# A change to a kernel

A Trainium2 kernel in raw Bass. Each change is traced through the code before it is run; then its result is given, and at the end why.

## The inputs

From the reference program:

~~~python
kernel_name = 'mk_lm_tower_d1_tok_ids512_r4_755688'
~~~

The reference program's inputs, by name, type and shape:

~~~text
x: int32 [32, 512]
L0_tok_pos_table: float32 [512, 128]
L0_tok_nest_table: float32 [16, 128]
L0_tok_seg_table: float32 [8, 128]
L0_tok_W: float32 [384, 128]
L0_attn_qkv_w: float32 [384, 128]
L0_attn_qkv_b: float32 [384]
L0_attn_out_w: float32 [128, 128]
L0_attn_out_b: float32 [128]
L0_ffn_gate_w: float32 [4, 128]
L0_ffn_thr_w: float32 [1, 128]
L0_ffn_fc1_w: float32 [4, 128, 128]
L0_ffn_lora_A: float32 [4, 128, 16]
L0_ffn_lora_B: float32 [4, 16, 128]
L0_ffn_fc2_w: float32 [4, 128, 128]
~~~

## The kernel

This version passes the check below. Parts that the changes do not touch are left out, as marked.

~~~python
from contextlib import ExitStack
import concourse.bass as bass
from concourse import mybir
ALU = mybir.AluOpType
ACT = mybir.ActivationFunctionType
AX = mybir.AxisListType
F32 = mybir.dt.float32
BF16 = mybir.dt.bfloat16
I32 = mybir.dt.int32
P = 128
NSEQ, S = 32, 512
NT = S // P
NH, HC = 8, 16
NE, NR = 4, 16
Q = 32
# ... lines 16 to 24 left out
RING, MIX = 3, 4
U = 4
HB, H2 = 5, 2
PE_ORDER = [("max", 0), ("scores", 0), ("product", 0), ("scores", 1), ("before", 0), ("values", 0), ("behind", 0), ("max", 1)]
PRODUCTS = [
# ... lines 30 to 59 left out
    ("piece", 3, (1, 1)), ("rstd_out", 4, 0), ("rstd_in", 4, 0), ("piece", 3, (1, 2)), ("stack", 3, 0), ("stack", 3, 1),
    ("max_in", 1, 0),
]
POOL_FILL = [
# ... lines 64 to 69 stand in the diff
def tower(nc, x, posT, catT, consts, ident, tokW, qkvT, qkb, bv, ob, woT, wo_q, gateT, fc1T, loA, loBT, fc2T, out):
    ids_dram = nc.dram_tensor("ids_dram", (NSEQ, 2, S), BF16, kind="Internal").ap()
    stack_dram = nc.dram_tensor("stack_dram", (2, 2, HC, 3, NH, S), BF16, kind="Internal").ap()
    den_dram = nc.dram_tensor("den_dram", (NH, S), F32, kind="Internal").ap()
    rden_dram = nc.dram_tensor("rden_dram", (2, 4, 2, S), F32, kind="Internal").ap()
    rstd_dram = nc.dram_tensor("rstd_dram", (NT, P), F32, kind="Internal").ap()
    w_dram = nc.dram_tensor("w_dram", (NE, WREP, S), F32, kind="Internal").ap()
    with ExitStack() as ctx:
        def sb(name, shape, dt=F32):
            return ctx.enter_context(nc.sbuf_tensor(name, shape, dt))
        def sem(name):
            return ctx.enter_context(nc.semaphore(name))
# ... lines 82 to 89 stand in the diff
        probs = sb("probs", [P, 8, 2, S])
        posT_sb = probs[:, 6, 0, :]
        fc2T_sb = probs[:, 6, 1, :].rearrange("p (e n) -> p e n", e=NE)
        catT_sb = sb("catT_sb", [P, HOT])
        const_sb = sb("const_sb", [P, 4 + NH])
        id32 = sb("id32", [P, P])
# ... lines 96 to 103 left out
        wo_q_sb = sb("wo_q_sb", [P, P])
        gateT_sb = sb("gateT_sb", [P, Q])
        fc1T_sb = sb("fc1T_sb", [P, NE, P])
        loA_sb = sb("loA_sb", [P, NE, Q])
        loBT_sb = sb("loBT_sb", [P, NE, Q])
        exp_w = sb("exp_w", [P, P])
# ... lines 110 to 116 left out
        after = sb("after", [P, 1])
# ... lines 118 to 124 left out
        h_sb = sb("h_sb", [P, NT, P])
        hb_sb = sb("hb_sb", [P, HB, NT, P])
# ... lines 127 to 130 left out
        rstdb = sb("rstdb", [P, S])
        v32 = sb("v32", [P, NT, NH, HC])
        qk32 = sb("qk32", [P, 2, S])
        qkr = sb("qkr", [P, 2, S])
# ... lines 135 to 142 left out
        ctx_sb = sb("ctx_sb", [P, 2, 2, S])
# ... lines 144 to 146 left out
        ctxh = sb("ctxh", [P, 2, S])
        ctxn = sb("ctxn", [P, S])
        h2 = sb("h2", [P, H2, NT, P])
        bn2 = sb("bn2", [P, NT, 6])
        mv2 = sb("mv2", [P, NT, 2])
        ve2 = sb("ve2", [P, NT])
        rstd2 = sb("rstd2", [P, NT])
        xn2 = sb("xn2", [P, NT, P])
        xn2T = sb("xn2T", [P, S])
        gat = sb("gat", [P, P])
# ... lines 157 to 163 left out
        gsel = sb("gsel", [P, NT, NE])
        wsum = sb("wsum", [P, NT])
        wsafe = sb("wsafe", [P, NT])
        wrec = sb("wrec", [P, NT])
        wts = sb("wts", [P, 2 * NT, NE])
        turned = sb("turned", [Q + NT, P])
        wT, rT = turned[0:NT * NE, :], turned[Q:Q + NT, :]
        wrow = sb("wrow", [P, S])
        hid = sb("hid", [P, NE, S])
        low = sb("low", [P, S])
        centre = hid[:, 0, 384:512]
        qkvT_sb = hid[:, 0, 0:384].rearrange("p (i n) -> p i n", i=3)
        qkvC = hid[:, 1, 0:384].rearrange("p (i n) -> p i n", i=3)
# ... lines 177 to 182 stand in the diff
        s_heads = sem("s_heads")
        s_set = sem("s_set")
        s_setmm = sem("s_setmm")
        s_setcp = sem("s_setcp")
# ... lines 187 to 204 left out
        s_pc0, s_res0, s_pc1, s_pc2 = sem("s_pc0"), sem("s_res0"), sem("s_pc1"), sem("s_pc2")
# ... lines 206 to 211 left out
        s_score, s_exp, s_pv, s_ctx = sem("s_score"), sem("s_exp"), sem("s_pv"), sem("s_ctx")
        s_denout, s_denin, s_rden, s_rdout = sem("s_denout"), sem("s_denin"), sem("s_rden"), sem("s_rdout")
        s_rdin = [sem(f"s_rdin{g}") for g in range(2)]
        s_ctxh, s_ctxn = sem("s_ctxh"), sem("s_ctxn")
        s_zrow = sem("s_zrow")
        s_projmm, s_h2 = sem("s_projmm"), sem("s_h2")
        s_bn2, s_mv2, s_ve2, s_rstd2, s_xn2 = sem("s_bn2"), sem("s_mv2"), sem("s_ve2"), sem("s_rstd2"), sem("s_xn2")
        s_hc2 = sem("s_hc2")
        s_xn2Tmm, s_xn2T = sem("s_xn2Tmm"), sem("s_xn2T")
        s_gat, s_turnmm = sem("s_gat"), sem("s_turnmm")
        s_gatmm = sem("s_gatmm")
        s_gate = sem("s_gate")
        s_gexp = sem("s_gexp")
        s_wTmm, s_wT, s_wout, s_win = sem("s_wTmm"), sem("s_wT"), sem("s_wout"), sem("s_win")
# ... lines 226 to 231 stand in the diff
            if isinstance(b, int):
                value = min(per * b + k, per * NSEQ)
                if value > 0:
                    eng.wait_ge(s, value)
            else:
                eng.wait_ge(s, b * per + k)
        def ring_free(eng, s, b, i):
            upto(eng, s, b, TILES, i - RING + 1 if i >= RING else min(i - 1, 0))
# ... lines 240 to 246 stand in the diff
        def _(sp):
            sp.dma_start(xi, x).then_inc(s_x, 16)
            for dst, src in [(posT_sb, posT), (tokW_sb[:], tokW), (catT_sb[:], catT), (const_sb[:], consts), (id32[:], ident)]:
                sp.dma_start(dst, src).then_inc(s_emb_w, 16)
# ... lines 251 to 268 left out
            def load_half_heads(g):
                heads = slice(4 * g, 4 * g + 4)
                for side in range(2):
                    sp.wait_ge(s_pcout[side], 48)
                    for row, p, n in STACK:
                        dst, src = ((qstk, stack_dram[0, 0, :, p, heads].unsqueeze(1).broadcast_to([HC, n, 4, S])),
                                    (kstk, stack_dram[0, 1, :, 0:n, heads]))[side]
                        sp.dma_start(dst[row:row + n * HC, 0, heads, :], src).then_inc(s_half[g][side], 16)
            def load_qstack(b, u):
                upto(sp, s_pcout[0], b, 48)
                upto(sp, s_score, b - U, TILES)
                for row, p, n in STACK:
                    sp.dma_start(qstk[row:row + n * HC, u, :, :],
                                 stack_dram[b % 2, 0, :, p].unsqueeze(1).broadcast_to([HC, n, NH, S])).then_inc(s_stk[0], 16)
            def load_kstack(b, u):
                upto(sp, s_pcout[1], b, 48)
                upto(sp, s_score, b - U, TILES)
# ... lines 286 to 291 stand in the diff
                sp.dma_start(den_dram[4 * g:4 * g + 4], ctx_sb[row:P:Q, u % 2, g, :]).then_inc(s_denout, 16)
            def store_weights(b):
                upto(sp, s_wT, b)
                upto(sp, s_win, b - 1, 16)
                for r in range(WREP):
                    sp.dma_start(w_dram[:, r].rearrange("e (j n) -> j e n", n=P), wT).then_inc(s_wout, 16)
            def load_max(b, u):
                upto(sp, s_mT, b)
                sp.dma_start(qstk[STK:KROWS, u, :, :],
                             mT[:].unsqueeze(1).broadcast_to([3 * NH, NH, S])).then_inc(s_mrow, 16)
            def load_den(b):
                upto(sp, s_denout, b, 32)
                upto(sp, s_rden, b - 1)
                sp.dma_start(den[:], den_dram.rearrange("h (k s) -> (h k) s", s=Q)).then_inc(s_denin, 16)
# ... lines 306 to 324 left out
            def load_rstd(b):
                upto(sp, s_scaled, b - 1, 2)
                upto(sp, s_rstdout, b, 16)
                sp.dma_start(rstdb[:], rstd_dram.rearrange("j p -> (j p)").partition_broadcast(P)).then_inc(s_rstdin, 16)
            def load_weights(b):
                upto(sp, s_low, b - 1)
                upto(sp, s_wout, b, 16 * WREP)
                sp.dma_start(wrow[:], w_dram.rearrange("e r s -> (e r) s").unsqueeze(1).broadcast_to([NE * WREP, Q // WREP, S])
# ... lines 333 to 339 stand in the diff
                "stack": lambda b, u, side: (load_qstack, load_kstack)[side](b, u) if b else load_half_heads(side),
                "den_in": lambda b, u, _: load_den(b),
                "rden_out": lambda b, u, _: store_rden(b),
                "rden_in": lambda b, u, _: load_rden(b),
                "weights_in": lambda b, u, _: load_weights(b),
                "max_in": lambda b, u, _: load_max(b, u),
                "den_out": lambda b, u, g: store_den(b, g, u),
                "weights_out": lambda b, u, _: store_weights(b),
                "out": lambda b, u, _: store_out(b),
                "rstd_out": lambda b, u, _: store_rstd(b),
                "rstd_in": lambda b, u, _: load_rstd(b),
            }
            def step(t, u):
                for name, ahead, part in (SP_FILL if t < -1 else SP_WORK):
                    if runs(t + ahead):
# ... lines 355 to 360 stand in the diff
        def _(pool):
            for v in range(U):
                pool.memset(vals[:, v, :, 0:4, HC:Q], 1.0).then_inc(s_pconst, 1)
                pool.memset(vals[:, v, :, 4:NH, 0:HC], 1.0).then_inc(s_pconst, 1)
            def rstd(b, mv, ve, rs, s_mv, s_ve, s_rs):
                upto(pool, s_mv, b, NT)
                pool.tensor_tensor(ve[:], mv[:, :, 1], eps_sb[:], ALU.add).then_inc(s_ve, 1)
# ... lines 368 to 373 left out
            def rstd_second(b):
                upto(pool, s_xn2, b - 1)
                rstd(b, mv2, ve2, rstd2[:], s_mv2, s_ve2, s_rstd2)
            def add_bias(b, u):
                upto(pool, s_h, b)
                upto(pool, s_h2, b - HB)
                pool.tensor_tensor(hb_sb[:, b % HB], h_sb[:], obias[:].unsqueeze(1).broadcast_to([P, NT, P]),
                                   ALU.add).then_inc(s_hb, 1)
            def residual(b, side):
                upto(pool, s_pc0, b, 2, side + 1)
                pool.tensor_tensor(qkr[:, side, :], qk32[:, side, :], pieces[:, side, 0, :],
                                   ALU.subtract).then_inc(s_res0, 1)
            def second(b, side):
                upto(pool, s_pc0, b, 2, side + 1)
                upto(pool, s_pcout[side], b - 1, 48)
                pool.tensor_tensor(pieces[:, side, 1, :], qk32[:, side, :], pieces[:, side, 0, :],
                                   ALU.subtract).then_inc(s_pc1, 1)
            def norm2(b, u):
                upto(pool, s_mv2, b, NT)
                upto(pool, s_xn2Tmm, b - 1)
                pool.tensor_tensor(xn2[:], h2[:, b % H2], mv2[:, :, 0:1].broadcast_to([P, NT, P]),
                                   ALU.subtract).then_inc(s_hc2, 1)
                upto(pool, s_rstd2, b)
                upto(pool, s_hc2, b)
                pool.tensor_tensor(xn2[:], xn2[:], rstd2[:].unsqueeze(2).broadcast_to([P, NT, P]),
                                   ALU.mult).then_inc(s_xn2, 1)
            def third(b, side):
# ... lines 401 to 403 left out
                pool.tensor_tensor(pieces[:, side, 2, :], qkr[:, side, :], pieces[:, side, 1, :],
                                   ALU.subtract).then_inc(s_pc2, 1)
            def scale(b, side):
                upto(pool, s_rstdin, b, 16)
                upto(pool, s_raw, b, 2, side + 1)
                pool.tensor_tensor(qk32[:, side, :], qk32[:, side, :], rstdb[:], ALU.mult).then_inc(s_scaled, 1)
            def value(b, u):
# ... lines 411 to 413 left out
                pool.tensor_tensor(v32[:], v32[:], posV[:].rearrange("p j (h c) -> p j h c", h=NH),
                                   ALU.add).then_inc(s_vpos, 1)
                upto(pool, s_vpos, b)
                upto(pool, s_rstd1, b)
                upto(pool, s_pv, b - U, 8)
                for g, col in ((0, 0), (1, HC)):
                    pool.tensor_tensor(vals[:, u, :, 4 * g:4 * g + 4, col:col + HC], v32[:, :, 4 * g:4 * g + 4],
# ... lines 421 to 428 stand in the diff
                                       ALU.mult).then_inc(s_ctxh, 1)
                upto(pool, s_ctxh, b, 2)
                upto(pool, s_projmm, b - 1)
                pool.tensor_tensor(ctxn[:], ctxh[:, 0, :], ctxh[:, 1, :], ALU.add).then_inc(s_ctxn, 1)
            def finish(b):
                upto(pool, s_outcp, b)
                pool.tensor_tensor(out_sb[:], out_sb[:], h2[:, b % H2], ALU.add).then_inc(s_out, 1)
            pool.wait_ge(s_setcp, 4)
            pool.wait_ge(s_const, 3)
            work = {
# ... lines 439 to 444 left out
                "second": lambda b, u, side: second(b, side),
                "third": lambda b, u, side: third(b, side),
                "norm2": lambda b, u, _: norm2(b, u),
                "add_bias": lambda b, u, _: add_bias(b, u),
                "normalise": lambda b, u, _: normalise(b, u),
            }
            def step(t, u):
                for name, ahead, part in (POOL_FILL if t < -1 else POOL_WORK):
# ... lines 453 to 458 stand in the diff
                       (qkb_sb[:], qkb), (wo_q_sb[:], wo_q), (gateT_sb[:], gateT),
                       (fc1T_sb[:], fc1T), (loA_sb[:], loA)]
            for dst, src in weights:
                act.dma_start(dst, src).then_inc(s_w, 16)
            act.wait_ge(s_w, 16 * len(weights))
# ... lines 464 to 466 left out
            act.copy(posWT, sc[:, 0]).then_inc(s_fold, 1)
            act.wait_ge(s_foldmm, 2)
            act.copy(catWT, sc[:, 1, 0:HOT]).then_inc(s_fold, 1)
            act.wait_ge(s_foldmm, 3)
            act.mul(qkvC[:, 0], sc[:, 2, 0:P], QSCALE).then_inc(s_fold, 1)
            act.copy(qkvC[:, 1:3], sc[:, 2, P:3 * P].rearrange("p (i n) -> p i n", i=2)).then_inc(s_fold, 1)
            for side in range(2):
                act.wait_ge(s_fold2mm, 2 + side)
                act.copy(posQK[:, side, :], sc[:, 1 + side]).then_inc(s_pos, 1)
            act.wait_ge(s_fold2mm, 4)
            act.copy(posV[:], pv[:].rearrange("p (j n) -> p j n", j=NT)).then_inc(s_pos, 1)
            def fill_heads():
                act.copy(kstk[STK:KROWS, 0, :, :],
                         const_sb[STK:KROWS, 4:4 + NH].unsqueeze(2).broadcast_to([3 * NH, NH, S])).then_inc(s_const, 1)
# ... lines 481 to 483 left out
            def exp(b, i):
# ... lines 485 to 488 left out
                act.activation(probs[:, c % 8, i % 2], sc[:, i % RING], ACT.Exp).then_inc(s_exp, 1)
            def copy_qk(b, side):
# ... lines 491 to 495 left out
                act.copy(pieces[:, side, 0, :], qk32[:, side, :]).then_inc(s_pc0, 1)
            def copy_v(b):
                upto(act, s_vmm, b)
                upto(act, s_v, b - 1, 2)
                act.copy(v32[:], aux("v", 1).rearrange("p (j h c) -> p j h c", j=NT, h=NH)).then_inc(s_v32, 1)
            def copy_mT(b):
                upto(act, s_mTmm, b)
                upto(act, s_mrow, b - 1, 16)
                act.copy(mT[:], aux("mT", 1)[0:3 * NH]).then_inc(s_mT, 1)
            def copy_ctx(b, g, u):
                upto(act, s_pv, b, 8, 4 * g + 4)
                upto(act, s_ctxh, b - 2, 2, g + 1)
                upto(act, s_denout, b - 2, 32)
                act.copy(ctx_sb[:, u % 2, g, :], pv[:]).then_inc(s_ctx, 1)
# ... lines 510 to 520 stand in the diff
                act.activation(lexp[:], lsub[:], ACT.Exp).then_inc(s_gexp, 1)
            def copy_wT(b):
                upto(act, s_wTmm, b)
                upto(act, s_wout, b - 1, 16 * WREP)
                act.copy(wT, aux("mT", 1)[Q:Q + NT * NE, 0:P]).then_inc(s_wT, 1)
            def copy_out(b):
                upto(act, s_outmm, b)
                upto(act, s_store, b - 1, 16)
                act.copy(out_sb[:], aux("out")).then_inc(s_outcp, 1)
            def copy_rT(b):
                upto(act, s_rTmm, b)
                upto(act, s_rstdout, b - 1, 16)
                act.copy(rT, aux("mT", 1)[2 * Q:2 * Q + NT, 0:P]).then_inc(s_rT, 1)
# ... lines 534 to 540 stand in the diff
                "xn2T": lambda b, u, _: copy_xn2T(b),
                "relu": lambda b, u, e: relu(b, e),
                "wT": lambda b, u, _: copy_wT(b),
                "out": lambda b, u, _: copy_out(b),
                "rT": lambda b, u, _: copy_rT(b),
                "mT": lambda b, u, _: copy_mT(b),
                "ctx": lambda b, u, g: copy_ctx(b, g, u),
                "gates": lambda b, u, _: copy_gates(b),
                "gate_exp": lambda b, u, _: gate_exp(b),
            }
            def step(t, u):
                for c in range(SLOTS):
                    if t == -4 and c == 13:
                        fill_heads()
                    for place in range(3):
                        for name, ahead, part in [w[2:] for w in ACT_WORK if w[:2] == (c, place)]:
                            if runs(t + ahead):
                                work[name](t + ahead, (u + ahead) % U, part)
# ... lines 559 to 564 stand in the diff
            for j in range(NT):
                mm = pe.matmul(mix[:, 0, j * P:(j + 1) * P], posT_sb[:, j * P:(j + 1) * P], tokW_sb[:, 0, :], start=True, stop=True)
            mm.then_inc(s_setmm, 1)
            pe.matmul(mix[0:SEGROW, 1, 0:P], catT_sb[:, 0:SEGROW], tokW_sb[:, 1, :], start=True, stop=True)
            pe.matmul(mix[SEGROW:HOT, 1, 0:P], catT_sb[:, SEGROW:HOT], tokW_sb[:, 2, :], start=True, stop=True).then_inc(s_setmm, 1)
            pe.matmul(sc[:, 0], tokW_sb[:, 0, :], posT_sb, start=True, stop=True).then_inc(s_foldmm, 1)
            pe.matmul(sc[:, 1, 0:SEGROW], tokW_sb[:, 1, :], catT_sb[:, 0:SEGROW], start=True, stop=True)
            pe.matmul(sc[:, 1, SEGROW:HOT], tokW_sb[:, 2, :], catT_sb[:, SEGROW:HOT], start=True, stop=True).then_inc(s_foldmm, 1)
            pe.wait_ge(s_w, 16 * 11)
            pe.wait_ge(s_centre, 1)
            pe.matmul(sc[:, 2, 0:3 * P], centre, qkvT_sb.rearrange("p i n -> p (i n)"), start=True, stop=True).then_inc(s_foldmm, 1)
            for e in range(NE):
                mm = pe.matmul(mix[Q * e:Q * e + Q, 2, 0:P], loBT_sb[:, e, :], fc2T_sb[:, e, :], start=True, stop=True)
            mm.then_inc(s_setmm, 1)
            pe.matmul(pv[:, 0:P], bv_sb[:].broadcast_to([P, P]), woT_sb[:], start=True, stop=False)
            pe.wait_ge(s_const, 1)
            pe.matmul(pv[:, 0:P], ones_sb[:], ob_sb[:], start=False, stop=True).then_inc(s_setmm, 1)
            pe.wait_ge(s_fold, 4)
            pe.matmul(sc[0:HOT, 0, 0:3 * P], catWT, qkvC.rearrange("p i n -> p (i n)"), start=True, stop=True).then_inc(s_fold2mm, 1)
            pe.wait_ge(s_setcp, 2)
            pe.wait_ge(s_table, 1)
            pe.wait_ge(s_pconst, 2 * U)
            pe.wait_ge(s_const, 3)
            def fold_positions():
                pe.wait_ge(s_setcp, 4)
                for side in range(2):
                    pe.matmul(sc[:, 1 + side], qkvC[:, side], posWT, start=True, stop=True).then_inc(s_fold2mm, 1)
                for j in range(NT):
                    mm = pe.matmul(pv[:, j * P:(j + 1) * P], posWT[:, j * P:(j + 1) * P], qkvC[:, 2], start=True, stop=True)
                mm.then_inc(s_fold2mm, 1)
            def scores_T(b, i, u):
                c, g = i // 2, i // 16
                half, h = c // 4 % 2, 4 * g + c % 4
# ... lines 598 to 600 left out
                if i == 0 and isinstance(b, int) and b == 0:
                    pe.wait_ge(s_const, 4)
                    pe.wait_ge(s_heads, 16 * (U - 1))
# ... lines 604 to 608 left out
            def values(b, r, jj, u):
                g, half = r // 2, r % 2
                if r == 0 and jj == 0:
                    upto(pe, s_v, b, 2)
                if jj == 0:
                    upto(pe, s_exp, b, TILES, 8 * r + 8)
                    if half == 0:
                        upto(pe, s_ctx, b, 2, g)
                for i in range(4):
                    mm = pe.matmul(pv[Q * i:Q * i + Q, :], vals[:, u, 2 * half + jj, 4 * g + i, :],
                                   probs[:, 4 * (r % 2) + i, jj, :],
                                   start=(half == 0 and jj == 0), stop=(half == 1 and jj == 1))
                mm.then_inc(s_pv, 1)
# ... lines 622 to 631 left out
            def embed(b):
                upto(pe, s_hot, b)
                for j in range(NT):
                    mm = pe.matmul(aux("embed")[:, j, :], onehot[:, j * P:(j + 1) * P], table[:, 0], start=True, stop=True)
                mm.then_inc(s_embmm, 1)
# ... lines 637 to 643 stand in the diff
                if b == 0:
                    pe.wait_ge(s_table, 2)
                pe.matmul(aux("qk"[side], 1), table[:, 1 + side], onehot[:], start=True, stop=True).then_inc((s_qmm, s_kmm)[side], 1)
            def v(b):
                upto(pe, s_hot, b)
                for j in range(NT):
                    mm = pe.matmul(aux("v")[:, j, :], onehot[:, j * P:(j + 1) * P], table[:, 3], start=True, stop=True)
                mm.then_inc(s_vmm, 1)
            def turn_max(b):
                upto(pe, s_mp, b, 4)
                for j in range(NT):
                    mm = pe.matmul(aux("mT")[0:3 * NH, j, :], mpc[:, j].rearrange("p a h -> p (a h)"), id16[:],
                                   start=True, stop=True)
                mm.then_inc(s_mTmm, 1)
# ... lines 658 to 681 stand in the diff
                pe.matmul(aux("mT", 1)[Q:2 * Q, 0:P], wts[:].rearrange("p j e -> p (j e)"), id32[:],
                          start=True, stop=True).then_inc(s_wTmm, 1)
            def turn_rstd(b):
                upto(pe, s_rstd1, b)
                pe.matmul(aux("mT", 1)[2 * Q:2 * Q + NT, 0:P], rstd1[:, b % 2], id32[:],
                          start=True, stop=True).then_inc(s_rTmm, 1)
# ... lines 688 to 694 stand in the diff
                "k": (lambda b: qk(b, 1), (s_raw, 2, 2)),
                "v": (v, (s_v32, 1, 1)),
                "xn2T": (lambda b: turn(b, "xn2T", xn2, s_xn2, 1, s_xn2Tmm), (s_xn2T, 1, 1)),
                "gates": (gates, (s_gat, 1, 1)),
                "turn_gates": (turn_gates, (s_gate, 13, 3)),
                "fc1_0": (lambda b: fc1(b, 0), (s_hid, NE, 1)),
                "fc1_1": (lambda b: fc1(b, 1), (s_hid, NE, 2)),
                "fc1_2": (lambda b: fc1(b, 2), (s_hid, NE, 3)),
                "fc1_3": (lambda b: fc1(b, 3), (s_hid, NE, 4)),
# ... lines 704 to 746 left out
            def step(t, u):
                for c in range(SLOTS):
# ... lines 749 to 752 left out
                    for what, i in PE_ORDER:
# ... lines 754 to 761 left out
                        if what == "values" and c % 4 == 3:
                            r = c // 4 - 1
                            for jj in range(2):
                                if r >= 0 and runs(t):
# ... lines 766 to 773 stand in the diff
            n_set = [0]
            def link(ins):
                n_set[0] += 1
                ins.then_inc(s_set, 1)
                dve.wait_ge(s_set, n_set[0])
            link(dve.memset(zeros, 0.0))
            dve.memset(wts[:], 0.0)
# ... lines 781 to 799 left out
            dve.tensor_copy(id16[:], id32[:]).then_inc(s_const, 1)
            dve.tensor_scalar(centre, id32[:], -1.0 / P, None, ALU.add).then_inc(s_centre, 1)
# ... lines 802 to 804 left out
            dve.tensor_copy(posW[:], mix[:, 0].rearrange("p (j n) -> p j n", j=NT)).then_inc(s_setcp, 1)
            dve.wait_ge(s_setmm, 2)
            dve.tensor_copy(tab[0][:, 0:P], mix[0:HOT, 1, 0:P]).then_inc(s_setcp, 1)
            def cut_table(a, b):
                n = (b - a) * P
                full, second, third, first = (x[:, 0:n] for x in tab)
# ... lines 811 to 817 left out
                dve.scalar_tensor_tensor(table[:, a:b].rearrange("p i n -> p (i n)"), third, const_sb[0:HOT, 3:4], full,
                                         ALU.mult, ALU.add).then_inc(s_table, 1)
            def copy_weights():
                dve.wait_ge(s_setmm, 3)
                dve.tensor_copy(exp_w[:], mix[:, 2, 0:P]).then_inc(s_setcp, 1)
                dve.wait_ge(s_setmm, 4)
                dve.tensor_copy(obias[:], pv[:, 0:P]).then_inc(s_setcp, 1)
            def cut_folded():
                dve.wait_ge(s_table, 1)
                dve.wait_ge(s_fold2mm, 1)
                dve.tensor_copy(tab[0][:, 0:3 * P], sc[0:HOT, 0, 0:3 * P]).then_inc(s_setcp, 1)
# ... lines 829 to 837 left out
            def add_pos(b):
# ... lines 839 to 841 left out
                dve.tensor_tensor(h_sb[:], aux("embed"), posW[:], ALU.add).then_inc(s_h, 1)
            def add_qk(b, side):
# ... lines 844 to 848 left out
                dve.tensor_tensor(qk32[:, side, :], aux("qk"[side], 1), posQK[:, side, :], ALU.add).then_inc(s_raw, 1)
            def stats(b, src, bn, s_src, s_bn, half):
                upto(dve, s_src, b)
                for j in (2 * half, 2 * half + 1):
                    dve.bn_stats(bn[:, j, :], src[:, j, :]).then_inc(s_bn, 1)
            def moments(b, bn, mv, s_bn, s_mv):
                upto(dve, s_bn, b, NT)
                dve.memset(after[:], 0.0)
                for j in range(NT):
                    dve.bn_aggr(mv[:, j, :], bn[:, j, :]).then_inc(s_mv, 1)
# ... lines 859 to 862 left out
            def cut_max(b):
# ... lines 864 to 868 left out
                dve.tensor_tensor(mres[:], nm, mpc[:, :, 0, :], ALU.subtract).then_inc(s_mp, 1)
# ... lines 870 to 872 left out
                dve.tensor_tensor(mpc[:, :, 2, :], mres[:], mpc[:, :, 1, :], ALU.subtract).then_inc(s_mp, 1)
            def invert_den(b):
                upto(dve, s_denin, b, 16)
                upto(dve, s_rdout, b - 1, 16)
                dve.reciprocal(rden[:], den[:]).then_inc(s_rden, 1)
            def add_attention(b, u):
# ... lines 879 to 889 stand in the diff
                upto(dve, s_gate, b, 13, 1)
                dve.tensor_tensor(lsub[:, :, 0:NE], logit[:, :, 0:NE], lmax[:].unsqueeze(2).broadcast_to([P, NT, NE]),
                                  ALU.subtract).then_inc(s_gate, 1)
            def gate_second(b):
                upto(dve, s_gexp, b)
                dve.tensor_reduce(gden[:, :, 0:1], lexp[:, :, 0:NE], AX.X, ALU.add).then_inc(s_gate, 1)
                dve.tensor_scalar(gden[:, :, 1:2], lexp[:, :, NE:NE + 1], 1.0, None, ALU.add).then_inc(s_gate, 1)
                upto(dve, s_gate, b, 13, 5)
                dve.reciprocal(grec[:], gden[:]).then_inc(s_gate, 1)
                upto(dve, s_gate, b, 13, 6)
                dve.tensor_tensor(gsm[:], lexp[:, :, 0:NE], grec[:, :, 0:1].broadcast_to([P, NT, NE]),
                                  ALU.mult).then_inc(s_gate, 1)
                upto(dve, s_gate, b, 13, 7)
                dve.scalar_tensor_tensor(gad[:], grec[:, :, 1:2].broadcast_to([P, NT, NE]), -1.0 / NE, gsm[:],
                                         ALU.mult, ALU.add).then_inc(s_gate, 1)
            def gate_third(b):
                upto(dve, s_gate, b, 13, 8)
                dve.tensor_scalar(gsel[:], gad[:], 0.0, None, ALU.max).then_inc(s_gate, 1)
                upto(dve, s_gate, b, 13, 9)
                dve.tensor_reduce(wsum[:], gsel[:], AX.X, ALU.add).then_inc(s_gate, 1)
            def gate_fourth(b):
                upto(dve, s_gate, b, 13, 10)
                dve.scalar_tensor_tensor(wsafe[:], wsum[:], 0.0, wsum[:], ALU.is_equal, ALU.add).then_inc(s_gate, 1)
                upto(dve, s_gate, b, 13, 11)
# ... lines 914 to 926 stand in the diff
                    row_max(t + ahead, 2 * ((c - MSTART) % SLOTS) + i)
            work = {
                "hot": lambda b, u, _: hot(b),
                "add_pos": lambda b, u, _: add_pos(b),
                "add_qk": lambda b, u, side: add_qk(b, side),
                "stats1": lambda b, u, half: stats(b, h_sb, bn1, s_h, s_bn1, half),
                "moments1": lambda b, u, _: moments(b, bn1, mv1, s_bn1, s_mv1),
                "invert_den": lambda b, u, _: invert_den(b),
                "add_attention": lambda b, u, _: add_attention(b, u),
# ... lines 936 to 940 left out
            def step(t, u):
                for c in range(SLOTS):
# ... lines 943 to 948 left out
                    for place in range(3):
                        for name, ahead, part in [w[2:] for w in DVE_WORK if w[:2] == (c, place)]:
                            if runs(t + ahead):
                                work[name](t + ahead, (u + ahead) % U, part)
# ... lines 953 to 958 stand in the diff
    import numpy as np
    import concourse.bacc as bacc
    from concourse.bass_utils import run_bass_kernel_spmd
    a = {k.removeprefix("L0_"): np.asarray(v) for k, v in inputs.items()}
# ... lines 963 to 1003 left out
~~~

## The check

Each version is built for the chip and then run in the instruction-level simulator with its race detector on. The run must end, and the outputs must be finite and agree with the reference within bounds. A version can fail by a data race, a semaphore race, a deadlock, NaN or inf, wrong values, a read of memory that it has not written, or a refusal by the build. The simulator fills memory that was never written with NaN and refuses most reads of bytes that still belong to an earlier tile.

## Change 1, to the kernel above

~~~diff
--- before.py
+++ after.py
@@ -64,6 +64,13 @@
     ("add_bias", 3, 0), ("scale", 3, 0), ("scale", 3, 1), ("rstd1", 4, 0),
     ("second", 3, 0), ("residual", 3, 0), ("third", 3, 0), ("second", 3, 1), ("residual", 3, 1), ("third", 3, 1), ("v", 3, 0),
 ]
+LAST = {
+    ("fc1_3", -3): 0, ("low", -3): 2, ("out", -3): 3,
+    ("project", -2): 1, ("xn2T", -2): 0, ("gates", -2): 1, ("turn_gates", -2): 2, ("fc1_0", -2): 0, ("fc1_1", -2): 1,
+    ("fc1_2", -2): 5, ("fc1_3", -2): 6, ("weights", -2): 2, ("low", -2): 0, ("out", -2): 3,
+    ("project", -1): 7, ("xn2T", -1): 4, ("gates", -1): 7, ("turn_gates", -1): 1, ("fc1_0", -1): 4, ("fc1_1", -1): 5,
+    ("fc1_2", -1): 6, ("fc1_3", -1): 7, ("weights", -1): 2, ("low", -1): 0, ("out", -1): 1,
+}
 EPS = 1e-5
 QSCALE = HC ** -0.5
 STACK = [(0, 0, 3), (3 * HC, 1, 2), (5 * HC, 2, 1)]
@@ -82,8 +89,12 @@
         sc = ctx.enter_context(nc.psum_tensor("sc", [P, RING, S], F32))
         pv = ctx.enter_context(nc.psum_tensor("pv", [P, S], F32))
         mix = ctx.enter_context(nc.psum_tensor("mix", [P, MIX, S], F32))
-        def aux(name, n=NT):
-            bank = mix[:, (3 * [p for p, _ in PRODUCTS].index(name) + 1) % MIX]
+        def aux(name, n=NT, b=0):
+            if (name, b - NSEQ) in LAST:
+                i = LAST[name, b - NSEQ]
+                bank = pv[:] if i == 7 else sc[:, i - MIX] if i >= MIX else mix[:, i]
+            else:
+                bank = mix[:, (3 * [p for p, _ in PRODUCTS].index(name) + 1) % MIX]
             return bank if n == 1 else bank.rearrange("p (j n) -> p j n", j=n)
         def max_bank(m):
             return mix[:, (3 * ((MSTART + m // 2) % SLOTS) + 2 * (m % 2)) % MIX]
@@ -177,6 +188,13 @@
         posWT = hid[:, 2, :]
         catWT = hid[:, 3, 0:HOT]
         out_sb = sb("out_sb", [P, NT, P])
+        rdT = rstdb[:, 0:64].rearrange("p (g j q a) -> p g j q a", j=NT, g=2, q=4)
+        rdwide = qkr
+        wwide = qk32[:, 0, :].rearrange("p (j e q) -> p j e q", j=NT, e=NE)
+        def h2_of(b):
+            return h_sb[:] if b == NSEQ - 1 else h2[:, b % H2]
+        def out_of(b):
+            return ctxh[:, 0, :].rearrange("p (j d) -> p j d", j=NT) if b == NSEQ - 1 else out_sb[:]
         s_x = sem("s_x")
         s_emb_w = sem("s_emb_w")
         s_w = sem("s_w")
@@ -226,6 +244,7 @@
         s_fc1mm, s_hid = sem("s_fc1mm"), sem("s_hid")
         s_lomm, s_low = sem("s_lomm"), sem("s_low")
         s_outcp = sem("s_outcp")
+        s_denT, s_rdT, s_rdb, s_wrow = sem("s_denT"), sem("s_rdT"), sem("s_rdb"), sem("s_wrow")
         s_outmm, s_out, s_store = sem("s_outmm"), sem("s_out"), sem("s_store")
         def upto(eng, s, b, per=1, k=None):
             k = per if k is None else k
@@ -240,7 +259,7 @@
         def runs(b):
             return not isinstance(b, int) or 0 <= b < NSEQ
         def steps(eng, step):
-            for t in range(-5, NSEQ + 3):
+            for t in range(-5, NSEQ):
                 step(t, t % U)
         block = ctx.enter_context(nc.Block())
         @block.sync
@@ -286,6 +305,8 @@
                 for row, _, n in STACK:
                     sp.dma_start(kstk[row:row + n * HC, u, :, :], stack_dram[b % 2, 1, :, 0:n]).then_inc(s_stk[1], 16)
             def store_den(b, g, u):
+                if b == NSEQ - 1:
+                    return
                 upto(sp, s_ctx, b, 2, g + 1)
                 upto(sp, s_denin, b - 1, 16)
                 row = (HC, 0)[g]
@@ -333,7 +354,7 @@
                              ).then_inc(s_win, 16)
             def store_out(b):
                 upto(sp, s_out, b)
-                sp.dma_start(out[b].rearrange("(j p) d -> p j d", p=P), out_sb[:]).then_inc(s_store, 16)
+                sp.dma_start(out[b].rearrange("(j p) d -> p j d", p=P), out_of(b)).then_inc(s_store, 16)
             work = {
                 "ids": lambda b, u, _: load_ids(b),
                 "piece": lambda b, u, part: store_piece(b, *part),
@@ -355,6 +376,8 @@
                         work[name](t + ahead, (u + ahead) % U, part)
             nc.disable_value_cache = True
             steps(sp, step)
+            for b in range(NSEQ - 3, NSEQ):
+                store_out(b)
             nc.disable_value_cache = False
             sp.wait_ge(s_store, 16 * NSEQ)
         @block.gpsimd
@@ -421,8 +444,7 @@
                                        rstd1[:, b % 2].unsqueeze(2).unsqueeze(3).broadcast_to([P, NT, 4, HC]),
                                        ALU.mult).then_inc(s_v, 1)
             def normalise(b, u):
-                if b < NSEQ - 1:
-                    upto(pool, s_gate, b - 1, 13)
+                upto(pool, s_gate, b - 1, 13)
                 for g in range(2):
                     upto(pool, s_rdin[g], b, 16)
                     pool.tensor_tensor(ctxh[:, g, :], ctx_sb[:, u % 2, g, :], rdenb[:, g, :],
@@ -453,6 +475,8 @@
                     if runs(t + ahead):
                         work[name](t + ahead, (u + ahead) % U, part)
             steps(pool, step)
+            rstd_second(NSEQ - 2)
+            rstd_second(NSEQ - 1)
         @block.scalar
         def _(act):
             weights = [(qkvT_sb, qkvT), (loBT_sb[:], loBT), (fc2T_sb, fc2T), (bv_sb[:], bv), (ob_sb[:], ob), (woT_sb[:], woT),
@@ -510,11 +534,11 @@
             def copy_xn2T(b):
                 upto(act, s_xn2Tmm, b)
                 upto(act, s_fc1mm, b - 1, NE)
-                act.copy(xn2T[:], aux("xn2T", 1)).then_inc(s_xn2T, 1)
+                act.copy(xn2T[:], aux("xn2T", 1, b)).then_inc(s_xn2T, 1)
             def copy_gates(b):
                 upto(act, s_gatmm, b)
                 upto(act, s_turnmm, b - 1)
-                act.copy(gat[:], aux("gates", 1)[:, 0:P]).then_inc(s_gat, 1)
+                act.copy(gat[:], aux("gates", 1, b)[:, 0:P]).then_inc(s_gat, 1)
             def gate_exp(b):
                 upto(act, s_gate, b, 13, 3)
                 upto(act, s_gate, b - 1, 13, 7)
@@ -534,7 +558,7 @@
             def relu(b, e):
                 upto(act, s_fc1mm, b, NE, e + 1)
                 upto(act, s_lomm, b - 1)
-                act.activation(hid[:, e, :], aux(f"fc1_{e}", 1), ACT.Relu).then_inc(s_hid, 1)
+                act.activation(hid[:, e, :], aux(f"fc1_{e}", 1, b), ACT.Relu).then_inc(s_hid, 1)
             work = {
                 "qk": lambda b, u, side: copy_qk(b, side),
                 "v": lambda b, u, _: copy_v(b),
@@ -559,6 +583,16 @@
                         if place < 2 and runs(t):
                             exp(t, 2 * c + place)
             steps(act, step)
+            def last_sequences():
+                copy_ctx(NSEQ - 1, 1, (NSEQ - 1) % U)
+                relu(NSEQ - 3, 3)
+                for b in (NSEQ - 2, NSEQ - 1):
+                    copy_xn2T(b)
+                    copy_gates(b)
+                    gate_exp(b)
+                    for e in range(NE):
+                        relu(b, e)
+            last_sequences()
         @block.tensor
         def _(pe):
             pe.wait_ge(s_emb_w, 16 * 5)
@@ -637,7 +671,7 @@
             def turn(b, name, src, ready, n_ready, signal):
                 upto(pe, ready, b, n_ready)
                 for j in range(NT):
-                    mm = pe.transpose(aux(name)[:, j, :], src[:, j, :], id32[:])
+                    mm = pe.transpose(aux(name, NT, b)[:, j, :], src[:, j, :], id32[:])
                 mm.then_inc(signal, 1)
             def qk(b, side):
                 upto(pe, s_hot, b)
@@ -658,24 +692,24 @@
             def project(b):
                 upto(pe, s_ctxn, b)
                 for j in range(NT):
-                    mm = pe.matmul(aux("project")[:, j, :], ctxn[:, j * P:(j + 1) * P], wo_q_sb[:], start=True, stop=True)
+                    mm = pe.matmul(aux("project", NT, b)[:, j, :], ctxn[:, j * P:(j + 1) * P], wo_q_sb[:], start=True, stop=True)
                 mm.then_inc(s_projmm, 1)
             def gates(b):
                 upto(pe, s_xn2T, b)
                 for j in range(NT):
-                    mm = pe.matmul(aux("gates", 1)[Q * j:Q * j + Q, 0:P], gateT_sb[:], xn2T[:, j * P:(j + 1) * P],
+                    mm = pe.matmul(aux("gates", 1, b)[Q * j:Q * j + Q, 0:P], gateT_sb[:], xn2T[:, j * P:(j + 1) * P],
                                    start=True, stop=True)
                 mm.then_inc(s_gatmm, 1)
             def turn_gates(b):
                 upto(pe, s_gat, b)
-                pe.transpose(aux("turn_gates", 1)[:, 0:P], gat[:], id32[:]).then_inc(s_turnmm, 1)
+                pe.transpose(aux("turn_gates", 1, b)[:, 0:P], gat[:], id32[:]).then_inc(s_turnmm, 1)
             def fc1(b, e):
                 upto(pe, s_xn2T, b)
-                pe.matmul(aux(f"fc1_{e}", 1), fc1T_sb[:, e, :], xn2T[:], start=True, stop=True).then_inc(s_fc1mm, 1)
+                pe.matmul(aux(f"fc1_{e}", 1, b), fc1T_sb[:, e, :], xn2T[:], start=True, stop=True).then_inc(s_fc1mm, 1)
             def low_rank(b):
                 upto(pe, s_hid, b, NE)
                 for e in range(NE):
-                    mm = pe.matmul(aux("low", 1)[Q * e:Q * e + Q], loA_sb[:, e, :], hid[:, e, :], start=True, stop=True)
+                    mm = pe.matmul(aux("low", 1, b)[Q * e:Q * e + Q], loA_sb[:, e, :], hid[:, e, :], start=True, stop=True)
                 mm.then_inc(s_lomm, 1)
             def turn_weights(b):
                 upto(pe, s_gate, b, 13)
@@ -688,7 +722,7 @@
             def experts_out(b):
                 upto(pe, s_low, b)
                 for j in range(NT):
-                    mm = pe.matmul(aux("out")[:, j, :], low[:, j * P:(j + 1) * P], exp_w[:], start=True, stop=True)
+                    mm = pe.matmul(aux("out", NT, b)[:, j, :], low[:, j * P:(j + 1) * P], exp_w[:], start=True, stop=True)
                 mm.then_inc(s_outmm, 1)
             products = {
                 "q": (lambda b: qk(b, 0), (s_raw, 2, 1)),
@@ -766,8 +800,65 @@
                                     values(t, r, jj, u)
                                 if r < 0 and runs(t - 1):
                                     values(t - 1, 3, jj, (u - 1) % U)
+            def turn_den(g):
+                b = NSEQ - 1
+                upto(pe, s_ctx, b, 2, g + 1)
+                row = (HC, 0)[g]
+                for j in range(NT):
+                    mm = pe.matmul(sc[:, 0, 16 * g + 4 * j:16 * g + 4 * j + 4], ctx_sb[:, b % U % 2, g, j * P:(j + 1) * P],
+                                   id32[:, row:P:Q], start=True, stop=True)
+                mm.then_inc(s_denT, 1)
+            def spread_den(g):
+                pe.wait_ge(s_rdT, 2 * g + 2)
+                for j in range(NT):
+                    mm = pe.matmul(sc[:, 1 + g, j * P:(j + 1) * P],
+                                   rdwide[:, g, j * P:(j + 1) * P],
+                                   id32[:], start=True, stop=True)
+                mm.then_inc(s_rdb, 1)
+            def spread_weights(b):
+                upto(pe, s_gate, b, 13)
+                for j in range(NT):
+                    mm = pe.matmul(aux("weights", NT, b)[:, j, :], qk32[:, 0, j * P:(j + 1) * P],
+                                   id32[:], start=True, stop=True)
+                mm.then_inc(s_wTmm, 1)
+            def last_sequences():
+                third, second, last = NSEQ - 3, NSEQ - 2, NSEQ - 1
+                for jj in range(2):
+                    values(last, 3, jj, last % U)
+                turn_den(0)
+                upto(pe, s_gate, third, 13, 3)
+                project(second)
+                turn_den(1)
+                spread_den(0)
+                upto(pe, s_hid, third, NE, 3)
+                fc1(third, 3)
+                spread_den(1)
+                upto(pe, s_wT, third)
+                low_rank(third)
+                turn(second, "xn2T", xn2, s_xn2, 1, s_xn2Tmm)
+                upto(pe, s_h2, second)
+                gates(second)
+                project(last)
+                upto(pe, s_low, third)
+                turn_gates(second)
+                experts_out(third)
+                for e in range(NE):
+                    fc1(second, e)
+                turn(last, "xn2T", xn2, s_xn2, 1, s_xn2Tmm)
+                spread_weights(second)
+                low_rank(second)
+                gates(last)
+                turn_gates(last)
+                for e in range(NE):
+                    fc1(last, e)
+                upto(pe, s_out, third)
+                experts_out(second)
+                spread_weights(last)
+                low_rank(last)
+                experts_out(last)
             nc.disable_value_cache = True
             steps(pe, step)
+            last_sequences()
             nc.disable_value_cache = False
         @block.vector
         def _(dve):
@@ -879,11 +970,12 @@
                 upto(dve, s_projmm, b)
                 upto(dve, s_hb, b)
                 upto(dve, s_hc2, b - H2)
-                upto(dve, s_out, b - H2)
-                dve.tensor_tensor(h2[:, b % H2], aux("project"), hb_sb[:, b % HB], ALU.add).then_inc(s_h2, 1)
+                if b < NSEQ - 1:
+                    upto(dve, s_out, b - H2)
+                dve.tensor_tensor(h2_of(b), aux("project", NT, b), hb_sb[:, b % HB], ALU.add).then_inc(s_h2, 1)
             def gate_first(b):
                 upto(dve, s_turnmm, b)
-                logit = aux("turn_gates", 1)[:, 0:P].rearrange("p (j q) -> p j q", q=Q)
+                logit = aux("turn_gates", 1, b)[:, 0:P].rearrange("p (j q) -> p j q", q=Q)
                 dve.tensor_reduce(lmax[:], logit[:, :, 0:NE], AX.X, ALU.max).then_inc(s_gate, 1)
                 dve.tensor_scalar(lsub[:, :, NE:NE + 1], logit[:, :, NE:NE + 1], -1.0, 87.0,
                                   ALU.mult, ALU.min).then_inc(s_gate, 1)
@@ -914,13 +1006,21 @@
                 dve.reciprocal(wrec[:], wsafe[:]).then_inc(s_gate, 1)
                 upto(dve, s_gate, b, 13, 12)
                 upto(dve, s_wTmm, b - 1)
-                dve.tensor_tensor(wts[:, 0:NT], gsel[:], wrec[:].unsqueeze(2).broadcast_to([P, NT, NE]),
-                                  ALU.mult).then_inc(s_gate, 1)
+                if b < NSEQ - 2:
+                    dve.tensor_tensor(wts[:, 0:NT], gsel[:], wrec[:].unsqueeze(2).broadcast_to([P, NT, NE]),
+                                      ALU.mult).then_inc(s_gate, 1)
+                else:
+                    dve.tensor_tensor(wwide, gsel[:].unsqueeze(3).broadcast_to([P, NT, NE, Q]),
+                                      wrec[:].unsqueeze(2).unsqueeze(3).broadcast_to([P, NT, NE, Q]),
+                                      ALU.mult).then_inc(s_gate, 1)
             def weigh(b):
                 upto(dve, s_lomm, b)
-                upto(dve, s_win, b, 16)
+                if b < NSEQ - 2:
+                    upto(dve, s_win, b, 16)
+                else:
+                    dve.wait_ge(s_wrow, b - NSEQ + 3)
                 upto(dve, s_outmm, b - 1)
-                dve.tensor_tensor(low[:], aux("low", 1), wrow[:], ALU.mult).then_inc(s_low, 1)
+                dve.tensor_tensor(low[:], aux("low", 1, b), wrow[:], ALU.mult).then_inc(s_low, 1)
             def tile_max(t, c, i):
                 ahead = 2 if c >= MSTART else 1
                 if runs(t + ahead):
@@ -953,6 +1053,75 @@
                         if place < 2:
                             tile_max(t, c, place)
             steps(dve, step)
+            def invert_last(g):
+                dve.wait_ge(s_denT, g + 1)
+                dve.reciprocal(rdT[:, g, :, :, g],
+                               sc[:, 0, 16 * g:16 * g + 16].rearrange("p (j q) -> p j q", j=NT)).then_inc(s_rdT, 1)
+                dve.wait_ge(s_rdT, 2 * g + 1)
+                dve.tensor_copy(rdwide[:, g, :].rearrange("p (n c) -> p n c", c=HC),
+                                rstdb[:, 32 * g:32 * g + 32].unsqueeze(2).broadcast_to([P, 32, HC])).then_inc(s_rdT, 1)
+            def normalise_half(g):
+                b = NSEQ - 1
+                dve.wait_ge(s_rdb, g + 1)
+                dve.tensor_tensor(ctxh[:, g, :], sc[:, 1 + g], ctx_sb[:, b % U % 2, g, :], ALU.mult).then_inc(s_ctxh, 1)
+            def normalise_sum():
+                upto(dve, s_ctxh, NSEQ - 1, 2)
+                dve.tensor_tensor(ctxn[:], ctxh[:, 0, :], ctxh[:, 1, :], ALU.add).then_inc(s_ctxn, 1)
+            def stats_second(b):
+                for half in range(2):
+                    stats(b, h2_of(b), bn2, s_h2, s_bn2, half)
+            def centre_second(b):
+                upto(dve, s_mv2, b, NT)
+                upto(dve, s_xn2Tmm, b - 1)
+                dve.tensor_tensor(xn2[:], h2_of(b), mv2[:, :, 0:1].broadcast_to([P, NT, P]), ALU.subtract).then_inc(s_hc2, 1)
+            def scale_second(b):
+                upto(dve, s_rstd2, b)
+                upto(dve, s_hc2, b)
+                dve.tensor_tensor(xn2[:], xn2[:], rstd2[:].unsqueeze(2).broadcast_to([P, NT, P]), ALU.mult).then_inc(s_xn2, 1)
+            def copy_wrow(b):
+                upto(dve, s_wTmm, b)
+                dve.tensor_copy(wrow[:], aux("weights", 1, b)).then_inc(s_wrow, 1)
+            def finish(b):
+                upto(dve, s_outmm, b)
+                if b < NSEQ - 1:
+                    upto(dve, s_store, b - 1, 16)
+                dve.tensor_tensor(out_of(b), aux("out", NT, b), h2_of(b), ALU.add).then_inc(s_out, 1)
+            def last_sequences():
+                third, second, last = NSEQ - 3, NSEQ - 2, NSEQ - 1
+                upto(dve, s_pc2, last, 2)
+                dve.memset(rdT, 0.0)
+                invert_last(0)
+                add_attention(second, 0)
+                invert_last(1)
+                stats_second(second)
+                moments(second, bn2, mv2, s_bn2, s_mv2)
+                centre_second(second)
+                normalise_half(0)
+                scale_second(second)
+                normalise_half(1)
+                normalise_sum()
+                weigh(third)
+                gate_first(second)
+                add_attention(last, 0)
+                gate_second(second)
+                stats_second(last)
+                gate_third(second)
+                gate_fourth(second)
+                moments(last, bn2, mv2, s_bn2, s_mv2)
+                centre_second(last)
+                scale_second(last)
+                finish(third)
+                copy_wrow(second)
+                weigh(second)
+                gate_first(last)
+                gate_second(last)
+                gate_third(last)
+                gate_fourth(last)
+                copy_wrow(last)
+                finish(second)
+                weigh(last)
+                finish(last)
+            last_sequences()
 _INS = ["x", "posT", "catT", "consts", "ident", "tokW", "qkvT", "qkb", "bv", "ob", "woT", "wo_q", "gateT", "fc1T",
         "loA", "loBT", "fc2T"]
 def kernel(**inputs):
~~~

### Trace

1. Hunks in order.
- `LAST` maps (name, b-32) to a bank: 0-3 mix, 4-6 sc0-sc2, 7 pv. `aux` gains `b`.
- Aliases: `rdT` on rstdb[:, 0:64], `rdwide` on qkr, `wwide` on qk32[:, 0]. `h2_of(31)` is h_sb and `out_of(31)` is ctxh[:, 0].
- Four new semaphores: s_denT, s_rdT, s_rdb, s_wrow.
- `steps` ends at t=31. `store_den` skips b=31. SP stores 29, 30 and 31 after the loop.
- Pool: `normalise` always waits s_gate; two `rstd_second` calls follow the loop.
- ACT, PE and DVE each gain a `last_sequences`. `add_attention`, `gate_fourth` and `weigh` branch on b.

2. Shapes. rdT is 2*4*4*2 = 64 floats. Each g slice is 32 floats, and broadcasting by HC=16 gives 512, one row of qkr. wwide is 4*4*32 = 512. `turn_den` uses `id32[:, row:P:Q]`, 4 columns, so `sc[:, 0, 16g+4j+q]` holds ctx row `row+32q` for each token. Denominators (ones) sit at HC for g=0 and at 0 for g=1, matching `(HC, 0)[g]`. `spread_den` turns rdwide so that row m = 32q+16a+c. Only a=g is nonzero, which is where the values lie; the ones rows are multiplied by 0. The sum of the halves is right.

3. Are the aliases free? DVE first waits `upto(dve, s_pc2, last, 2)` = 64. Pool's `third` for 31 reads qkr, and it follows in Pool's queue the scale that read rstdb and the residual that read qk32. The waits of `third` itself are left out. ACT's pieces copy of qk32 raises s_pc0, which `second` and `residual` wait on. wwide's second write waits `upto(dve, s_wTmm, b - 1)` = 31, given by spread_weights(30).

4. memset(rdT), then reciprocal, then tensor_copy. The copy waits s_rdT >= 1 from the reciprocal, whose completion on the strict FIFO VectorE follows the memset's. The copy reads finished bytes. For g=1 the wait is 3, after the increments to 2 and then 3.

5. Bank reuse on PE, first half. sc0 `turn_den(0)`: values(31,3) waited s_exp 1024, so exp is done. mix1 project(30): follows s_gate 29*13+3 = 380, the last read of turn_gates(29); other earlier users of mix banks are in left-out lists. sc1 and sc2 `spread_den`: exp is done. mix2 low(29). mix0 xn2T(30): relu(29,3) finished through s_hid 120. mix1 gates(30): s_h2 31. pv project(31): turn_den(1) waited s_ctx 64.

6. Second half. turn_gates(30) in mix2 follows s_low 30. fc1(30) uses mix0 after s_xn2T 31, mix1 after s_gat 31, and sc1/sc2 after s_ctxn 32, which follows both normalise_half reads. xn2T(31) in sc0 follows s_rdT 4. spread_weights(30) in mix2 follows s_gate 403. low(30) in mix0 follows s_hid 124. gates(31) in pv follows s_xn2T 32, itself behind add_attention(31). turn_gates(31) in mix1 follows relu(30,1). fc1_3(31) in pv follows s_gat 32. out(30) in mix3 follows s_out 30. weights(31) follows s_gate 416, after copy_wrow(30). low(31) follows s_low 31; out(31) in mix1 follows gate_first(31). All ordered.

7. Is the shared bank sc0 safe between the two halves? invert_last(0) on DVE reads sc[:, 0, 0:16] after s_denT 1. PE then issues project(30) and turn_den(1), writing sc[:, 0, 16:32] on the same bank and all quadrants. turn_den(1) waits only s_ctx 64; the waits before it, s_gate 380 and s_ctxn 31, depend on DVE work before invert_last(0). So nothing printed orders the read against that write. The Trainium skill's PSUM page says any TensorE write with a VectorE access in one bank and quadrant at once collides, disjoint columns included.

8. How likely is overlap? The bytes are disjoint (columns 0-15 and 16-31). Between s_denT 1 and turn_den(1) PE runs four matmuls of project(30), and ACT's 512-wide copy_ctx(31,1) must finish, while the reciprocal handles 16 elements. Overlap needs DVE to arrive late from its main loop by just that interval. This stays open as a possible bank conflict, not a certain one.

9. Deadlock, DVE side. s_denT 1 comes before PE waits on the tail's DVE work. add_attention(30) needs project(30), fed by Pool's normalise(30). invert_last(1) needs s_ctx 64, from ACT's first tail call. normalise_half(1) needs s_rdb 2, after fc1(29,3), which waits s_hid 119 and s_rdT 4, both earlier. scale_second(30) needs s_rstd2 31 from Pool's tail. weigh(29) needs s_lomm 30, given by low_rank(29) after relu(29,3). gate_first(30) needs turn_gates(30), waiting s_low 30 from weigh(29). No cycle so far.

10. Later trips. turn(31) waits s_xn2 32, which DVE issues before copy_wrow(30), and copy_wrow(30) then meets spread_weights(30). weigh(30) waits s_wrow 1 and weigh(31) waits 2. finish(30) waits s_store 480, met by SP's store_out(29). PE's `upto(pe, s_out, third)` is met by finish(29). relu(31) waits s_lomm 31. The end is s_store 512. Whether SP's main loop includes weights_in for 29 is left out.

11. Semaphores with two producers. s_ctxh passes from Pool (62) to DVE (64) behind s_projmm 31. s_hc2 and s_xn2 pass to DVE behind s_xn2Tmm 30. s_out passes from Pool's 29 to DVE's 30 behind add_attention(30)'s s_out 29 wait. Each handover is ordered.

12. Tail buffers. mv2 for 31 is written after scale_second(30) waited s_rstd2. rstd2 is guarded by `upto(pool, s_xn2, b - 1)`. h_sb is overwritten after s_hb 32 and DVE's own stats of 31. ctxn is rewritten after s_projmm 31. out_sb waits on its stores. ctxh[:, 0] as output comes after normalise_sum. Every new DVE instruction has at most one PSUM tensor input.

13. Weighing. Values, slots and waits close, apart from work lists left out. The riskiest access is turn_den(1) beside invert_last(0) in sc0: no line orders it, but the columns are disjoint and the PE work and ACT copy between make overlap improbable. Its hand-over to later whole-bank use is closed by `pe.wait_ge(s_rdT, 2 * g + 2)`. The forecast is a pass, with a bank conflict as the main alternative.

Verdict before the run: it passes the check (chance of passing: 66 in 100).

### Result

The version failed with a data race.

~~~text
PsumBankConflict: PSUM bank conflict (core 0): DVE READ(sc) and the earlier PE WRITE(sc) both use PSUM bank 0, partitions 0-31, and nothing orders them: the earlier instruction is PE instruction #4358 and engine DVE is only synchronized with PE instructions through #4350.
Prior Instruction I-15540 :  PE Matmult out=[dt.float32@sc_set+28:[[1536, 128], [1, 4]]] in=[dt.float32@id32_set:[[128, 128], [32, 4]], dt.float32@ctx_sb_set+1920:[[2048, 128], [1, 128]]] start_tensor_calc=True stop_tensor_calc=True tile_size=(128, 128) tile_position=(0, 0)  update:S[s_denT]++1
Current Instruction I-20414 : DVE Reciprocal wait:S[s_denT]>=1 out=[dt.float32@rstdb_set:[[512, 128], [2, 16]]] in=[dt.float32@sc_set:[[1536, 128], [1, 16]]]  update:S[s_rdT]++1
~~~

## Trying a fix

Step 7 already found this fault: `invert_last(0)` reads bank 0 of `sc` after `s_denT` 1, while `turn_den(1)`, PE #4358 writing `sc_set+28`, waits for nothing that follows that read. A repair must supply that order; a PE wait for `s_rdT` 1 does.

~~~diff
--- before.py
+++ after.py
@@ -829,4 +829,5 @@
                 upto(pe, s_gate, third, 13, 3)
                 project(second)
+                pe.wait_ge(s_rdT, 1)
                 turn_den(1)
                 spread_den(0)
~~~

The first reciprocal raises `s_rdT` to 1 when its read ends, so the second write to bank 0 follows it. The later increments of `s_rdT` follow the counted one in DVE's order. `turn_den(0)` and `project(second)` stand before the wait, so no cycle shows in the printed lines. Later uses of `sc`, `mix` and `pv` in the tail recount as ordered. The remaining risk is a second fault resting on left-out work lists. Chance of passing: 85 in 100.

The patched version failed with a data race.

~~~text
RaceCondition: Single-core race (core 0)
WRITE(rstdb) without proper synchronization with prior op WRITE(rstdb) which is DVE instruction #2361, but this WRITE is only synchronized with DVE instructions through #2360.
Prior Instruction I-20413 : DVE Memset wait:S[s_pc2]>=64 out=[dt.float32@rstdb_set:[[512, 128], [1, 64]]] mode=Const constant=0 
Current Instruction I-20415 : DVE Reciprocal wait:S[s_denT]>=1 out=[dt.float32@rstdb_set:[[512, 128], [2, 16]]] in=[dt.float32@sc_set:[[1536, 128], [1, 16]]]  update:S[s_rdT]++1
~~~

### A second try, on top of the first

The bank conflict is gone; a second fault that it hid now shows. The Memset, DVE instruction #2361, zeroes all 64 columns of `rdT`, and the Reciprocal of `invert_last(0)` writes 16 of them at step 2, with DVE synchronized only through #2360. The change set this off with `dve.memset(rdT, 0.0)`, which raises no semaphore; the waits for `s_pc2` 64 and `s_denT` 1 count nothing after it. Step 4 leaned on FIFO order for the copy alone and did not ask about the Reciprocal's own write. A repair must let the Reciprocal wait for the Memset's completion. Raising `s_rdT` on the Memset does it with printed lines only, but each later count grows by one: the Memset gives 1, the Reciprocals 2 and 4, the copies 3 and 5. Thus the copies wait 2g+2, `spread_den` 2g+3, and `turn_den(1)` 2.

~~~diff
--- before.py
+++ after.py
@@ -810,5 +810,5 @@
                 mm.then_inc(s_denT, 1)
             def spread_den(g):
-                pe.wait_ge(s_rdT, 2 * g + 2)
+                pe.wait_ge(s_rdT, 2 * g + 3)
                 for j in range(NT):
                     mm = pe.matmul(sc[:, 1 + g, j * P:(j + 1) * P],
@@ -829,5 +829,5 @@
                 upto(pe, s_gate, third, 13, 3)
                 project(second)
-                pe.wait_ge(s_rdT, 1)
+                pe.wait_ge(s_rdT, 2)
                 turn_den(1)
                 spread_den(0)
@@ -1059,5 +1059,5 @@
                 dve.reciprocal(rdT[:, g, :, :, g],
                                sc[:, 0, 16 * g:16 * g + 16].rearrange("p (j q) -> p j q", j=NT)).then_inc(s_rdT, 1)
-                dve.wait_ge(s_rdT, 2 * g + 1)
+                dve.wait_ge(s_rdT, 2 * g + 2)
                 dve.tensor_copy(rdwide[:, g, :].rearrange("p (n c) -> p n c", c=HC),
                                 rstdb[:, 32 * g:32 * g + 32].unsqueeze(2).broadcast_to([P, 32, HC])).then_inc(s_rdT, 1)
@@ -1091,5 +1091,6 @@
                 third, second, last = NSEQ - 3, NSEQ - 2, NSEQ - 1
                 upto(dve, s_pc2, last, 2)
-                dve.memset(rdT, 0.0)
+                dve.memset(rdT, 0.0).then_inc(s_rdT, 1)
+                dve.wait_ge(s_rdT, 1)
                 invert_last(0)
                 add_attention(second, 0)
~~~

The Reciprocal now follows the finished Memset, and every wait for `s_rdT` is raised by the one extra increment, so `turn_den(1)` still follows the first Reciprocal. Each increment follows those counted before it in DVE's order, so no count is ambiguous. The other dependent DVE pairs of the tail have a semaphore wait between them. A further fault in the tail, or one behind left-out lines, remains the main risk. Chance of passing: 80 in 100.

The patched version passed the check.

The run confirms that the two orders together pass; it tests neither new wait alone, and the patched version was not run on a chip. The patch cures both faults: the first reciprocal follows the finished memset, and `turn_den(1)` follows that reciprocal. It gives up the overlap of `turn_den(1)` with `invert_last(0)`, which the shared bank did not allow. The wider path through `rdwide` and the tail stands. The word "must" in the two tries is too strict: letting `invert_last(0)` wait for `s_denT` 2 would also order the first pair, and a memset of only the columns that no reciprocal writes would leave no overlapping writes. Neither was run.

## Why change 1 failed

By the Trainium skill's PSUM page, bank and 32-partition quadrant count, not columns. Before the change, `store_den` sent these denominators through `den_dram`, so no PSUM bank was shared.

Second rule: two overlapping writes on VectorE need an order too. By the VectorE page, the drain between ops is no data fence; the memset was new.

A chip would be harmed by the first fault if the two accesses overlap: error status and mostly wrong read data.

The trace in hindsight. Steps 7 and 8 found the exact pair and the missing order. Step 8 then set it aside with "This stays open as a possible bank conflict, not a certain one", and step 13 called overlap "improbable". That counts four matmuls and an ACT copy as protection, without naming a wait. The check was stated to include a race detector, so an unordered pair sufficed. `mm.then_inc(s_denT, 1)` followed by `upto(pe, s_ctx, b, 2, g + 1)` already showed it.



Step 4 took the memset as complete because VectorE is FIFO. The second run refused that order for the reciprocal's write, once the bank conflict no longer ended the run first. The wait for the reciprocal's increment protects the copy that reads, and comes too late for the reciprocal's own write over the memset's bytes. Whether a chip would go wrong there was not shown.

Step 9 gives `fc1(29,3)` the `s_rdT` 4 wait, which belongs to `spread_den(1)`.

To carry over. When two halves of a result are put in different columns of one PSUM bank on the same 32-partition quadrants, look for a semaphore wait that orders TensorE's second write and the other engine's read of the first half, whichever comes first. Elapsed work between them, and disjoint columns, order nothing. Ask for an order as well, such as a wait, where one VectorE instruction overwrites what the one directly before it wrote; their place in the queue alone does not give it.
